# A change to a kernel

A Trainium2 kernel in raw Bass. Each change is traced through the code before it is run; then its result is given, and at the end why.

## The inputs

From the reference program:

~~~python
kernel_name = 'mk_prb_d1_jaxref_r8_77c25b'
~~~

The reference program's inputs, by name, type and shape:

~~~text
L0_attn_source: float32 [32, 256, 128]
L0_attn_Wq: float32 [16, 128, 64]
L0_attn_bq: float32 [16, 64]
L0_attn_Wk: float32 [16, 128, 64]
L0_attn_bk: float32 [16, 64]
L0_attn_Wv: float32 [16, 128, 64]
L0_attn_bv: float32 [16, 64]
L0_attn_Wc: float32 [1024, 128]
L0_attn_bc: float32 [128]
L0_ffn_gate_w: float32 [8, 128]
L0_ffn_gate_b: float32 [8]
L0_ffn_w1: float32 [8, 256, 128]
L0_ffn_b1: float32 [8, 256]
L0_ffn_w3: float32 [8, 256, 128]
L0_ffn_b3: float32 [8, 256]
L0_ffn_w2: float32 [8, 128, 128]
L0_ffn_b2: float32 [8, 128]
L0_ffn_sw1: float32 [256, 128]
L0_ffn_sb1: float32 [256]
L0_ffn_sw3: float32 [256, 128]
L0_ffn_sb3: float32 [256]
L0_ffn_sw2: float32 [128, 128]
L0_ffn_sb2: float32 [128]
~~~

## The kernel

This version passes the check below. Parts that the changes do not touch are left out, as marked.

~~~python
from contextlib import ExitStack
import numpy as np
import concourse.bass as bass
from concourse import mybir
ALU = mybir.AluOpType
ACT = mybir.ActivationFunctionType
AX = mybir.AxisListType
F32 = mybir.dt.float32
F32R = mybir.dt.float32r
I32 = mybir.dt.int32
U32 = mybir.dt.uint32
P = 128
H, DK = 16, 64
PAIRS = H // 2
STEPS = PAIRS
E = 8
NE = E + 1
LIMIT = 7.0
ALPHA = 1.702
EPS = 1e-5
MASKED = -1e30
GROUP = 4
HALVES = 2
FIRST_R, END_R = 6, 30
R_PER_SEQ = STEPS - 2
def is_int(v):
    return isinstance(v, int)
def units_before(b):
    if is_int(b) and b <= FIRST_R:
        return 2 * b
    if is_int(b) and b > END_R:
        return 2 * FIRST_R + STEPS * (END_R - FIRST_R) + 2 * (b - END_R)
    return STEPS * b - (STEPS - 2) * FIRST_R
def adds_before(b):
    if is_int(b):
        if b <= FIRST_R:
            return max(b - 1, 0)
        n = FIRST_R - 1 + 1 + 3
        if b <= END_R:
            return n + 7 * (b - FIRST_R - 1)
        n += 7 * (END_R - FIRST_R - 1) + 4
        return n + (b - END_R - 1)
    return 7 * b + (FIRST_R + 3 - 7 * (FIRST_R + 1))
def add_index_of_seq(b):
    late = 3 if not is_int(b) or FIRST_R <= b < END_R else 0
    return adds_before(b + 1) + late
def add_index_of_tile(b, j):
    if j >= 3:
        return adds_before(b + 1) + j - 3
    late = 0 if is_int(b) and b == FIRST_R else 3
    return adds_before(b) + late + 1 + j
# ... lines 52 to 56 left out
        there = not is_int(b) or 0 <= b < end
        self.shared = there and s < 2
        self.routed = there and s >= 2 and routing
        self.there = self.shared or self.routed
        self.tt, self.j, self.b = s, s - 2, b
# ... lines 62 to 66 left out
def build(nc, source, Wq, bq, Wk, bk, Wv, bv, Wc, bc, gate_w, gate_b, w1, b1, w3, b3, w2, b2,
          sw1, sb1, sw3, sb3, sw2, sb2, out):
    B, L, D = source.shape
    assert D == P and L == 2 * P
    KT = L // P
    TILES = B * KT
    TOKENS = TILES * P
    GROUPS = TILES // GROUP
    HT = TILES // HALVES
    RT = 2 * HT + E
    assert RT * HALVES == R_PER_SEQ * (END_R - FIRST_R)
    SCALE = float(DK) ** -0.5
    QCOLS = [L - P * kt for kt in range(KT)]
    QOFF = [sum(QCOLS[:kt]) for kt in range(KT)]
    SW = sum(QCOLS)
    HALF_SEQS = B // HALVES
    SMALL, CONSTS = 6, 7
    RT_CHOSEN, RT_STEPS = 25, 52
    x_rows = source.rearrange("b l d -> (b l) d")
    out_rows = out.rearrange("b l d -> (b l) d")
    xnT_dram = nc.dram_tensor("xnT_dram", (B, P, 2 * L), F32).ap()
    xn_dram = nc.dram_tensor("xn_dram", (TOKENS + P, P), F32).ap()
    sum_dram = nc.dram_tensor("sum_dram", (TOKENS + P, P), F32).ap()
    slots_dram = [nc.dram_tensor(f"slots_dram{h}", (P * RT, 2), I32).ap() for h in range(HALVES)]
    ctx = ExitStack()
    with ctx:
        def sb(name, shape, dt=F32):
            return ctx.enter_context(nc.sbuf_tensor(name, shape, dt))
        def ps(name):
            return ctx.enter_context(nc.psum_tensor(name, [P, 512], F32))
        def sem(name):
            return ctx.enter_context(nc.semaphore(name))
        ident = sb("ident", [P, P])
# ... lines 100 to 102 left out
        before = sb("before", [P, P], F32R)
# ... lines 104 to 144 left out
        pairs = sb("pairs", [P, HALVES, 2, HT, 2], I32)
        slot_row = sb("slot_row", [P, HALVES, 2, HT], U32)
        tile_e = sb("tile_e", [P, RT])
        tile_expert = sb("tile_expert", [P, HALVES * RT], I32)
        slots = sb("slots", [P, HALVES * RT, 2], I32)
# ... lines 150 to 160 left out
        xu = sb("xu", [P, 2, P])
        xuT = [sb(f"xuT{part}", [P, 2, P], F32R) for part in range(2)]
# ... lines 163 to 171 left out
        p_qk, p_v, p_s0, p_s1, p_o, p_acc, p_h, p_t = [ps(n) for n in
            ("p_qk", "p_v", "p_s0", "p_s1", "p_o", "p_acc", "p_h", "p_t")]
# ... lines 174 to 192 left out
        slots_init = sem("slots_init")
# ... lines 194 to 207 left out
        rt = sem("rt")
        gate_sub = sem("gate_sub")
        gate_exp = sem("gate_exp")
        counted = sem("counted")
        scattered = sem("scattered")
        slots_in = sem("slots_in")
        xT_in = [sem(f"xT_in{i}") for i in range(2)]
        qk_proj = sem("qk_proj")
        qk_ready = sem("qk_ready")
# ... lines 217 to 220 left out
        v_proj = sem("v_proj")
        v_scaled = sem("v_scaled")
        av_done = sem("av_done")
        heads_ready = sem("heads_ready")
# ... lines 225 to 229 left out
        xuT_done = sem("xuT_done")
        xuT_hi = sem("xuT_hi")
        xuT_lo = sem("xuT_lo")
# ... lines 233 to 241 left out
        aT_ready = sem("aT_ready")
        yu_done = sem("yu_done")
        yu_ready = sem("yu_ready")
        out_stored = sem("out_stored")
        waits_apart = sem("waits_apart")
        def apart(eng):
            eng.sem_inc(waits_apart, 1)
        def unit(b, s):
            return Unit(b, s, B)
        def group_at(b, s, late):
            if not is_int(b):
                return None
            k = STEPS * b + s - late
            g = k // 2 + 1
            return g if k >= 0 and k % 2 == 0 and g < GROUPS else None
        def half_at(b, s, late):
            if not is_int(b):
                return None
            for h in range(HALVES):
                if STEPS * b + s == 2 * (GROUPS // HALVES * (h + 1) - 2) + 3 + late:
                    return h
            return None
        def w13_raw(e):
            return raw[:, 2 + e % 2, 0:4 * P].rearrange("p (w u d) -> p w u d", w=2, u=2)
        def w2_raw():
            return raw[:, 0:2, :].rearrange("p a b -> p (a b)")[:, 0:NE * P].rearrange("p (e f) -> p e f", e=NE)
# ... lines 268 to 270 left out
        def main_loop(eng, sequence):
            for i in range(FIRST_R // 2 + 1):
                for par in range(2):
                    sequence(i, par)
            with eng.Fori(FIRST_R // 2 + 1, END_R // 2) as i:
                for par in range(2):
                    sequence(i, par)
            for i in range(END_R // 2, B // 2):
                for par in range(2):
                    sequence(i, par)
        @block.sync
        def _(sp):
# ... lines 283 to 297 left out
            def load_x(g):
                sp.dma_start(xg[:, g % 2], x_rows[g * GROUP * P:(g + 1) * GROUP * P].rearrange("(t p) d -> p t d", p=P)).then_inc(xg_in[g % 2], 16)
# ... lines 300 to 325 left out
            def store_xn(g):
                sp.wait_ge(xn_done, g + 1)
                sp.dma_start(xn_dram[g * GROUP * P:(g + 1) * GROUP * P].rearrange("(t p) d -> p t d", p=P), xg[:, g % 2]).then_inc(xn_stored[g % 2], 16)
            def store_xnT(g):
                sp.wait_ge(xnT_lo, g + 1)
                for part in range(2):
                    n = GROUP // KT
                    dst = xnT_dram[g * n:(g + 1) * n].rearrange("s p (a l) -> p s a l", a=2)[:, :, part]
                    sp.dma_start(dst, xnT[part][:, g % 2].bitcast(F32).rearrange("p (s l) -> p s l", l=L)).then_inc(xnT_stored[g % 2], 16)
            def load_seq(b, par):
                sp.dma_start(xT[par][:, :, :].bitcast(F32).rearrange("p a l -> p (a l)"),
                             xnT_dram[bass.ds(b, 1)].rearrange("s p n -> (s p) n")).then_inc(xT_in[par], 16)
            def copy_out(lo, hi):
                def rows(t):
                    return t[lo:hi].rearrange("(a r) d -> a (r d)", a=P)
                sp.dma_start(rows(out_rows), rows(sum_dram)).then_inc(out_stored, 16)
            store_xn(0)
            store_xnT(0)
            sp.wait_ge(xnT_stored[0], 32)
            load_seq(0, 0)
# ... lines 346 to 349 left out
            for b in range(FIRST_R):
                for s in range(STEPS):
# ... lines 352 to 358 left out
                    g = group_at(b, s, 1)
                    if g is not None:
                        store_xnT(g)
                    h = half_at(b, s, 6)
                    if h is not None:
                        sp.wait_ge(scattered, 16 * 2 * HT * (h + 1))
                        sp.dma_start(slots[:, h * RT:(h + 1) * RT, :].rearrange("p j c -> p (j c)"),
                                     slots_dram[h].rearrange("(p j) c -> p (j c)", p=P)).then_inc(slots_in, 16)
                sp.wait_ge(qk_proj, PAIRS * (b + 1))
                g = (b + 2) // (GROUP // KT)
                sp.wait_ge(xnT_stored[g % 2], 32 * (g // 2 + 1))
                load_seq(b + 2, b % 2)
            def reload(i0, i1):
                with sp.Fori(i0, i1) as i:
                    for par in range(2):
                        sp.wait_ge(qk_proj, PAIRS * (2 * i + par + 1))
                        apart(sp)
                        load_seq(2 * i + par + 2, par)
            last = RT - 1
# ... lines 378 to 389 left out
        def _(pool):
            for t in (b13, bvr, b2r):
                pool.memset(t[:, :].bitcast(F32), 0.0).then_inc(zeroed, 1)
            pool.memset(ident[:, :], 0.0).then_inc(zeroed, 1)
            pool.memset(mask[:, :], 0.0).then_inc(zeroed, 1)
            pool.memset(before_f[:, :], 1.0).then_inc(zeroed, 1)
# ... lines 396 to 400 left out
            pool.affine_select(out=before_f[:, :], in_=before_f[:, :], compare_op=ALU.is_ge, fill=0.0,
                               base=-1, pattern=[[1, P]], channel_multiplier=-1).then_inc(consts, 1)
            pool.iota(token_no[:, :], [[P, TILES]], base=0, channel_multiplier=1).then_inc(consts, 1)
            pool.iota(tile_no[:, :], [[1, RT]], base=0, channel_multiplier=0,
                      allow_small_or_imprecise_dtypes=True).then_inc(consts, 1)
            empty = raw[:, 2, 0:2 * RT].bitcast(I32).rearrange("p (j c) -> p j c", c=2)
            pool.wait_ge(wT_done, NE)
            pool.iota(empty[:, :, 0], [[0, RT]], base=TOKENS, channel_multiplier=1).then_inc(consts, 1)
            pool.memset(empty[:, :, 1], 0).then_inc(consts, 1)
            pool.wait_ge(consts, CONSTS)
            for h in range(HALVES):
                pool.dma_start(slots_dram[h].rearrange("(p j) c -> p (j c)", p=P), empty.rearrange("p j c -> p (j c)")).then_inc(slots_init, 16)
            def scatter_slots(h):
                pool.wait_ge(slots_init, 16 * HALVES)
                pool.wait_ge(rt, RT_STEPS * (h + 1))
                for c in range(2):
                    for t in range(HT):
                        pool.indirect_dma_start(
                            out=slots_dram[h][:, :], out_offset=bass.IndirectOffsetOnAxis(ap=slot_row[:, h, c, t:t + 1], axis=0),
                            in_=pairs[:, h, c, t, :], in_offset=None).then_inc(scattered, 16)
            def gather(u):
                if is_int(u.r) and u.r in (0, RT):
                    pool.wait_ge(slots_in, 16 * (u.r // RT + 1))
                if not is_int(u.r) and u.j == 0:
                    pool.wait_ge(slots_in, 16 * HALVES)
                if not is_int(u.r) or u.r >= R_PER_SEQ:
                    pool.wait_ge(added, 16 * (add_index_of_tile(u.b - 1, u.j) + 1))
                pool.tensor_copy(slot[:, u.j, :], slots[:, bass.ds(u.r, 1), :].rearrange("p a c -> p (a c)")).then_inc(slot_ready, 1)
                if not is_int(u.r) or u.r >= 2:
                    pool.wait_ge(xuT_done, u.r - 1)
                    apart(pool)
                pool.wait_ge(slot_ready, u.r + 1)
                apart(pool)
                pool.indirect_dma_start(out=xu[:, u.j % 2, :], out_offset=None, in_=xn_dram[:, :],
                                        in_offset=bass.IndirectOffsetOnAxis(ap=slot[:, u.j, 0:1].bitcast(U32), axis=0)).then_inc(xu_in[u.j % 2], 16)
            def before_add(n):
                if is_int(n) and n == 0:
                    pool.wait_ge(sum_init, 16 * 6)
                else:
                    pool.wait_ge(added, 16 * n)
                    apart(pool)
            def add_tile(u):
                pool.wait_ge(yu_ready, u.r + 1)
                apart(pool)
                before_add(add_index_of_tile(u.b, u.j))
                pool.indirect_dma_start(out=sum_dram[:, :], out_offset=bass.IndirectOffsetOnAxis(ap=slot[:, u.j, 0:1].bitcast(U32), axis=0),
                                        in_=yu[:, u.q, :], in_offset=None, compute_op=ALU.add).then_inc(added, 16)
            def add_seq(b, par):
                pool.wait_ge(y_ready, b + 1)
                apart(pool)
                before_add(add_index_of_seq(b))
                pool.dma_start(sum_dram[bass.ds(b * L, L)].rearrange("(t p) d -> p t d", p=P), yout[par][:, :, :],
                               accum_op=ALU.add).then_inc(added, 16)
            def sequence(i, par):
                b = 2 * i + par
                for s in range(STEPS):
                    h = half_at(b, s, 5)
                    if h is not None:
                        scatter_slots(h)
                    nxt = unit(b, s + 2)
                    if s + 2 < STEPS and nxt.routed:
                        gather(nxt)
                    u = unit(b, s - 3)
                    if u.routed:
                        add_tile(u)
                    if s == 3 and not (is_int(b) and b == 0):
                        add_seq(b - 1, 1 - par)
# ... lines 468 to 470 left out
        def _(act):
            for i in range(3):
                act.wait_ge(raw_qkv_in, 48)
                act.activation(wqkv[0][:, i, :], raw[:, i, :], ACT.Copy).then_inc(qkv_hi, 1)
            def load_stats(g):
                act.dma_start(xs[:, g % 2], x_rows[g * 2 * GROUP * P:(g + 1) * 2 * GROUP * P].rearrange("(t p) d -> p t d", p=P)).then_inc(xs_in[g % 2], 16)
            for e in range(NE):
# ... lines 478 to 482 left out
                for w in range(2):
                    act.activation(w13[0][:, (4 * e + 2 * w) * P:(4 * e + 2 * w + 2) * P].rearrange("p (two j) -> p two j", two=2),
                                   p_s[e % 2][:, 2 * P * w:2 * P * (w + 1)].rearrange("p (j two) -> p two j", two=2),
                                   ACT.Copy).then_inc(wT_hi, 1)
            for k, bank in enumerate((p_o, p_h, p_t)):
                n = min(4, NE - 4 * k)
                act.wait_ge(wT_done, NE + k + 1)
                act.activation(w2T[:, 4 * k * P:(4 * k + n) * P], bank[:, 0:n * P], ACT.Copy, scale=0.5).then_inc(w2T_ready, 1)
            act.activation(gateT[0][:, :], p_t[:, P:P + E], ACT.Copy).then_inc(wT_hi, 1)
            act.wait_ge(moments_done, 1)
            act.activation(rstd[:, :], rstd[:, :], ACT.Sqrt).then_inc(std_done, 1)
            def split_xnT(g):
                act.wait_ge(xnT_done, g + 1)
                if g >= 2:
                    act.wait_ge(xnT_stored[g % 2], 32 * (g // 2))
                act.activation(xnT[0][:, g % 2, :], p_t[:, :], ACT.Copy).then_inc(xnT_hi, 1)
            def copy_logits(g):
                act.wait_ge(gate_done, g + 1)
                act.activation(logits[:, g * GROUP:(g + 1) * GROUP, :].rearrange("p t e -> p (t e)"), p_t[:, 0:GROUP * E],
                               ACT.Copy).then_inc(logits_ready, 1)
            def qk_evac(b, p):
                act.wait_ge(qk_proj, PAIRS * b + p + 1)
                for j in range(2):
                    ins = act.activation(qk[:, p % 2, j, :], p_qk[:, j * L:(j + 1) * L], ACT.Identity, bias=bqk[:, j, p:p + 1])
                ins.then_inc(qk_ready, 1)
            def exps(b, p, hh):
                if hh == 0 and not (is_int(b) and b == 0 and p < 2):
                    act.wait_ge(av_done, PAIRS * b + p - 1)
                act.wait_ge(masked, 2 * (PAIRS * b + p) + hh + 1)
                for kt in range(KT):
                    cols = slice(QOFF[kt], QOFF[kt] + QCOLS[kt])
                    ins = act.activation(probs[:, p % 2, hh, cols], masked_s[:, p % 2, hh, cols], ACT.Exp,
                                         bias=neg_max[:, p % 2, hh, kt:kt + 1], scale=-1.0,
                                         accum_out=denom[:, p % 2, kt, hh:hh + 1])
                ins.then_inc(probs_ready, 1)
            def heads_evac(b, p):
                act.wait_ge(av_done, PAIRS * b + p + 1)
                if not (is_int(b) and b == 0 and p < 2):
                    act.wait_ge(wc_done, PAIRS * b + p - 1)
                act.activation(headsT[:, p % 2, :], p_o[:, 0:L], ACT.Copy).then_inc(heads_ready, 1)
            def split_xu(u):
                act.wait_ge(xuT_done, u.r + 1)
                act.activation(xuT[0][:, u.q, :], p_t[:, 0:P], ACT.Copy).then_inc(xuT_hi, 1)
            def copy_h1(u):
                act.wait_ge(h_done, u.n + 1)
                act.activation(h1[:, u.q, :], p_h[:, 0:2 * P], ACT.Copy).then_inc(h1_copied, 1)
            def tanh(u):
                act.wait_ge(g_ready, u.n + 1)
                act.activation(th[:, u.q, :], gmin[:, u.q, :], ACT.Tanh, scale=ALPHA / 2).then_inc(tanh_done, 1)
            def evac_aT(u):
                act.wait_ge(aT_done, u.n + 1)
                act.activation(aT[:, u.q, :], p_t[:, P:2 * P], ACT.Copy).then_inc(aT_ready, 1)
            def weigh(u):
                act.wait_ge(yu_done, u.r + 1)
                if not is_int(u.r) or u.r >= 2:
                    b, j = (u.b, u.j - 2) if u.j >= 2 else (u.b - 1, u.j + R_PER_SEQ - 2)
                    act.wait_ge(added, 16 * (add_index_of_tile(b, j) + 1))
                act.activation(yu[:, u.q, :], p_t[:, 2 * P:3 * P], ACT.Copy, scale=weight_of_slot[:, u.j, :]).then_inc(yu_ready, 1)
            def sequence(i, par):
                b = 2 * i + par
                for s in range(STEPS):
                    g = group_at(b, s, 1)
                    if g is not None:
                        split_xnT(g)
                    g = group_at(b, s, 2)
                    if g is not None:
                        copy_logits(g)
                    u = unit(b, s + 1)
                    if s + 1 < STEPS and u.routed:
                        split_xu(u)
                    exps(b, s, 0)
                    if unit(b, s - 1).there:
                        evac_aT(unit(b, s - 1))
                    exps(b, s, 1)
                    if unit(b, s).there:
                        copy_h1(unit(b, s))
                    if s + 1 < PAIRS:
                        qk_evac(b, s + 1)
                    elif not (is_int(b) and b == B - 1):
                        qk_evac(b + 1, 0)
                    if unit(b, s).there:
                        tanh(unit(b, s))
                    if unit(b, s - 2).routed:
                        weigh(unit(b, s - 2))
                    if not (is_int(b) and b == 0 and s == 0):
                        heads_evac(*((b, s - 1) if s else (b - 1, PAIRS - 1)))
                    h = half_at(b, s, 1)
                    if h is not None:
                        act.wait_ge(gate_sub, h + 1)
                        act.activation(score[:, :, :], score[:, :, :], ACT.Exp).then_inc(gate_exp, 1)
# ... lines 573 to 578 left out
        def _(pe):
            def three(dst, stat, mov, start, stop, **kw):
                pe.matmul(dst, stat[0], mov[0], start=start, stop=False, **kw)
                pe.matmul(dst, stat[1], mov[0], start=False, stop=False, **kw)
                return pe.matmul(dst, stat[0], mov[1], start=False, stop=stop, **kw)
# ... lines 584 to 599 left out
            def wait_turned(b, s):
                if STEPS * b + s >= 2:
                    pe.wait_ge(aT_ready, units_before(b) + min(max(s - 1, 0), 2))
            def turn_xn(g, b, s):
                pe.wait_ge(xn_done, g + 1)
                if g >= 1:
                    pe.wait_ge(logits_ready, g)
                wait_turned(b, s)
                for t in range(GROUP):
                    ins = pe.transpose(p_t[:, t * P:(t + 1) * P], xg[:, g % 2, t, :], ident[:, :])
                ins.then_inc(xnT_done, 1)
            def gate(g, b, s):
                pe.wait_ge(xnT_lo, g + 1)
                wait_turned(b, s)
                for t in range(GROUP):
                    cols = slice(t * P, (t + 1) * P)
                    ins = three(p_t[:, t * E:(t + 1) * E], [xnT[k][:, g % 2, cols] for k in range(2)],
                                [gateT[k][:, :] for k in range(2)], start=True, stop=True, skip_group_check=True)
                ins.then_inc(gate_done, 1)
            def count_tokens(h, b):
                pe.wait_ge(hgl_done, units_before(b + 1))
                pe.wait_ge(rt, RT_STEPS * h + RT_CHOSEN)
                m = chosen[:, :, :].rearrange("p t e -> p (t e)")
                pe.matmul(p_h[:, 0:HT * E], before[:, :], m, start=True, stop=True, skip_group_check=True)
                pe.matmul(p_h[:, HT * E:2 * HT * E], ones[:, :], m, start=True, stop=True, skip_group_check=True).then_inc(counted, 1)
            def turn_xu(u):
                pe.wait_ge(xu_in[u.j % 2], 16 * ((u.r - u.j % 2) // 2 + 1) if is_int(u.r) else 8 * (u.r - u.j % 2) + 16)
                if not is_int(u.r) or u.r >= 1:
                    pe.wait_ge(yu_ready, outs_before(u))
                pe.wait_ge(aT_ready, units_before(u.b) + (u.tt - 2))
                pe.transpose(p_t[:, 0:P], xu[:, u.j % 2, :], ident[:, :]).then_inc(xuT_done, 1)
            def outs_before(u):
                base = R_PER_SEQ * (u.b - FIRST_R)
                s = u.tt - 1
                return base - 1 if s == 1 else base + max(s - 4, 0)
            def unit_in(u, par):
                if not (is_int(u.n) and u.n == 0):
                    pe.wait_ge(hgl_done, u.n)
                for h in range(HALVES):
                    if u.tt == 0 and is_int(u.b) and half_at(u.b - 1, 2, 3) == h:
                        pe.wait_ge(rt, RT_STEPS * (h + 1))
                if u.shared:
                    stat = [xT[par][:, k, u.tt * P:(u.tt + 1) * P] for k in range(2)]
                    w, bias = [w[:, E * 4 * P:] for w in w13], b13[:, E * 4 * P:]
                else:
                    pe.wait_ge(xuT_lo, u.r + 1)
                    stat = [xuT[k][:, u.q, :] for k in range(2)]
                    at = bass.ds(expert[u.j] * (4 * P), 4 * P)
                    w, bias = [w[:, at] for w in w13], b13[:, at]
                three(p_h[:, :], stat, w, start=True, stop=False)
                pe.matmul(p_h[:, :], ones2[:, :], bias, start=False, stop=True).then_inc(h_done, 1)
            def unit_turn(u, b, s):
                pe.wait_ge(a_ready, u.n + 1)
                g = group_at(b, s, 1)
                if g is not None:
                    pe.wait_ge(xnT_lo, g + 1)
                g = group_at(b, s, 2)
                if g is not None:
                    pe.wait_ge(logits_ready, g + 1)
                nxt = unit(b, s + 1)
                if s + 1 < STEPS and nxt.routed:
                    pe.wait_ge(xuT_lo, nxt.r + 1)
                if unit(b, s - 3).routed:
                    pe.wait_ge(yu_ready, unit(b, s - 3).r + 1)
                pe.transpose(p_t[:, P:2 * P], act_a[:, u.q, :], ident[:, :]).then_inc(aT_done, 1)
            def unit_out(u, b, s):
                pe.wait_ge(aT_ready, u.n + 1)
                nxt = unit(b, s - 1)
                if nxt.there:
                    pe.wait_ge(aT_ready, nxt.n + 1)
                if u.shared:
                    pe.matmul(p_acc[:, u.tt * P:(u.tt + 1) * P], aT[:, u.q, :], w2T[:, E * P:], start=False, stop=False,
                              skip_group_check=True)
                else:
                    at = bass.ds(expert[u.j] * P, P)
                    dst = p_t[:, 2 * P:3 * P]
                    pe.matmul(dst, aT[:, u.q, :], w2T[:, at], start=True, stop=False, skip_group_check=True)
                    pe.matmul(dst, ones2[:, :], b2r[:, at], start=False, stop=True, skip_group_check=True).then_inc(yu_done, 1)
            def project_qk(b, p, par):
                if p == 0:
                    pe.wait_ge(xT_in[par], 16 * ((b - par) // 2 + 1) if is_int(b) else 8 * (b - par) + 16)
                if not (is_int(b) and b == 0 and p == 0):
                    pe.wait_ge(qk_ready, PAIRS * b + p)
                for j in range(2):
                    ins = three(p_qk[:, j * L:(j + 1) * L], [w[:, j, p * P:(p + 1) * P] for w in wqkv],
                                [xT[par][:, k, :] for k in range(2)], start=True, stop=True)
                ins.then_inc(qk_proj, 1)
            def scores(b, p):
                pe.wait_ge(qk_ready, PAIRS * b + p + 1)
                for hh in range(2):
                    if not (is_int(b) and b == 0 and p == 0):
                        pe.wait_ge(masked, 2 * (PAIRS * b + p) + hh - 1)
                    rows = slice(DK * hh, DK * (hh + 1))
                    for kt in range(KT):
                        ins = pe.matmul(p_s[hh][:, QOFF[kt]:QOFF[kt] + QCOLS[kt]],
                                        qk[rows, p % 2, 1, kt * P:(kt + 1) * P], qk[rows, p % 2, 0, kt * P:L],
                                        start=True, stop=True, skip_group_check=True)
                    ins.then_inc(scores_done, 1)
            def project_v(b, g, par):
                if not (is_int(b) and b == 0 and g == 0):
                    pe.wait_ge(v_scaled, PAIRS * b + 2 * g)
                cols = slice(g * 2 * P, (g + 1) * 2 * P)
                for kt in range(KT):
                    dst = p_v[:, kt * 2 * P:(kt + 1) * 2 * P]
                    three(dst, [xT[par][:, k, kt * P:(kt + 1) * P] for k in range(2)],
                          [w[:, 2, cols] for w in wqkv], start=True, stop=False)
                    ins = pe.matmul(dst, ones2[:, :], bvr[:, cols], start=False, stop=True)
                ins.then_inc(v_proj, 1)
            def values(b, p):
                pe.wait_ge(v_scaled, PAIRS * b + p + 1)
                if not (is_int(b) and b == 0 and p == 0):
                    pe.wait_ge(heads_ready, PAIRS * b + p)
                for kt in range(KT):
                    for hh in range(2):
                        rows = slice(DK * hh, DK * (hh + 1))
                        ins = pe.matmul(p_o[rows, kt * P:L], vs[:, p % 2, kt, rows],
                                        probs[:, p % 2, hh, QOFF[kt]:QOFF[kt] + QCOLS[kt]],
                                        start=(kt == 0), stop=(kt == KT - 1), skip_group_check=True)
                ins.then_inc(av_done, 1)
            def out_projection(b, p):
                pe.wait_ge(heads_ready, PAIRS * b + p + 1)
                if p == 0 and not (is_int(b) and b == 0):
                    pe.wait_ge(y_ready, b)
                for tt in range(KT):
                    ins = pe.matmul(p_acc[:, tt * P:(tt + 1) * P], headsT[:, p % 2, tt * P:(tt + 1) * P], wc[:, p, :],
                                    start=(p == 0 and tt == 0), stop=False, skip_group_check=True)
                ins.then_inc(wc_done, 1)
            def pair_before(b, s, late):
                if s >= late:
                    return b, s - late
                return None if is_int(b) and b == 0 else (b - 1, s - late + PAIRS)
            expert = [None] * R_PER_SEQ
            def load_expert(r, j):
                expert[j] = pe.value_load(tile_expert[0:1, bass.ds(r, 1)], min_val=0, max_val=E - 1)
            def sequence(i, par):
                b = 2 * i + par
                r0 = R_PER_SEQ * (b - FIRST_R)
                for s in range(STEPS):
                    g = group_at(b, s, 1)
                    if g is not None:
                        turn_xn(g, b, s)
                    g = group_at(b, s, 2)
                    if g is not None:
                        gate(g, b, s)
                    h = half_at(b, s, 3)
                    if h is not None:
                        count_tokens(h, b)
                    nxt = unit(b, s + 1)
                    if s + 1 < STEPS and nxt.routed:
                        if is_int(nxt.r) and nxt.r % RT == 0:
                            pe.wait_ge(rt, RT_STEPS * (nxt.r // RT + 1))
                        turn_xu(nxt)
                    scores(b, s)
                    if unit(b, s - 1).there:
                        unit_turn(unit(b, s - 1), b, s)
                    u = unit(b, s)
                    if u.routed:
                        load_expert(u.r, u.j)
                    if u.there:
                        unit_in(u, par)
                    if s % 2 == 0:
                        project_v(b, s // 2, par)
                    if s + 1 < PAIRS:
                        project_qk(b, s + 1, par)
                    elif not (is_int(b) and b == B - 1):
                        project_qk(b + 1, 0, 1 - par)
                    if pair_before(b, s, 2):
                        out_projection(*pair_before(b, s, 2))
                    u = unit(b, s - 2)
                    if u.there:
                        if u.routed and s < 2:
                            load_expert(u.r, u.j)
                        unit_out(u, b, s)
                    if pair_before(b, s, 1):
                        values(*pair_before(b, s, 1))
            turn_xn(0, 0, 0)
            gate(0, 0, 0)
            pe.wait_ge(weights_ready, 3)
            pe.wait_ge(bias_in, 16 * 8)
            pe.wait_ge(small_in, 16 * SMALL)
            pe.wait_ge(logits_ready, 1)
            project_qk(0, 0, 0)
            main_loop(pe, sequence)
            out_projection(B - 1, PAIRS - 2)
            values(B - 1, PAIRS - 1)
            out_projection(B - 1, PAIRS - 1)
        @block.vector
        def _(dve):
# ... lines 788 to 798 left out
            def by_parity(t, k):
                return t[:, :].rearrange("p (j two) -> p two j", two=2) if k == 0 else t[:, :]
            def as_parity(t, k):
                return t[:, :].rearrange("p (two j) -> p two j", two=2) if k == 0 else t[:, :]
            for k in range(3):
                dve.tensor_copy(as_parity(bias_rows[1][k], k), by_parity(bias_rows[0][k], k)).then_inc(bias_hi, 1)
            for k in range(3):
                dve.wait_ge(bias_hi, k + 1)
                dve.tensor_tensor(as_parity(bias_rows[2][k], k), by_parity(bias_rows[0][k], k), as_parity(bias_rows[1][k], k).bitcast(F32),
                                  ALU.subtract).then_inc(bias_lo, 1)
            for i in range(3):
                dve.wait_ge(qkv_hi, i + 1)
# ... lines 811 to 816 left out
            def statistics(g):
                dve.wait_ge(xs_in[g % 2], 16 * (g // 2 + 1))
                for t in range(2 * GROUP):
                    ins = dve.bn_stats(stats[:, g % 2, t, :], xs[:, g % 2, t, :])
                ins.then_inc(stats_done, 1)
                dve.wait_ge(stats_done, g + 1)
                for t in range(2 * GROUP):
                    ins = dve.bn_aggr(moments[:, 2 * GROUP * g + t, :], stats[:, g % 2, t, :])
                return ins
# ... lines 826 to 828 left out
                    def halves(t):
                        return t[:, (4 * e + 2 * w) * P:(4 * e + 2 * w + 2) * P].rearrange("p (two j) -> p two j", two=2)
# ... lines 831 to 844 left out
            def normalise(g):
                dve.wait_ge(xg_in[g % 2], 16 * (g // 2 + 1))
                for t in range(GROUP):
                    n = g * GROUP + t
                    ins = dve.tensor_scalar(xg[:, g % 2, t, :], xg[:, g % 2, t, :], moments[:, n, 0:1], rstd[:, n:n + 1],
                                            ALU.subtract, ALU.mult)
                ins.then_inc(xn_done, 1)
            def split_xnT(g):
                dve.wait_ge(xnT_hi, g + 1)
                if g >= 2:
                    dve.wait_ge(xnT_stored[g % 2], 32 * (g // 2))
                dve.tensor_tensor(xnT[1][:, g % 2, :], p_t[:, :], xnT[0][:, g % 2, :].bitcast(F32), ALU.subtract).then_inc(xnT_lo, 1)
            k = [0]
            def then(ins):
                k[0] += 1
                ins.then_inc(rt, 1)
                dve.wait_ge(rt, k[0])
            def over_experts(t):
                return t[:, :].unsqueeze(2).to_broadcast([P, HT, E])
            def subtract_max(h):
                lg = logits[:, h * HT:(h + 1) * HT, :]
                dve.wait_ge(logits_ready, GROUPS // HALVES * (h + 1))
                then(dve.tensor_reduce(red[0][:, :], lg, AX.X, ALU.max))
                dve.tensor_tensor(score[:, :, :], lg, over_experts(red[0]), ALU.subtract).then_inc(gate_sub, 1)
# ... lines 869 to 920 left out
            def mask_and_max(b, p):
                for hh in range(2):
                    if hh == 0 and not (is_int(b) and b == 0 and p < 2):
                        dve.wait_ge(probs_ready, 2 * (PAIRS * b + p - 1))
                        apart(dve)
                    dve.wait_ge(scores_done, 2 * (PAIRS * b + p) + hh + 1)
                    apart(dve)
                    for kt in range(KT):
                        cols = slice(QOFF[kt], QOFF[kt] + QCOLS[kt])
                        ins = dve.tensor_tensor_reduce(out=masked_s[:, p % 2, hh, cols], in0=p_s[hh][:, cols],
                                                       in1=mask[:, 0:QCOLS[kt]], scale=-SCALE, scalar=-MASKED,
                                                       op0=ALU.add, op1=ALU.min, accum_out=neg_max[:, p % 2, hh, kt:kt + 1])
                    ins.then_inc(masked, 1)
            def scale_values(b, p):
                dve.wait_ge(probs_ready, 2 * (PAIRS * b + p) + 2)
                dve.reciprocal(rdenom[:, p % 2], denom[:, p % 2]).then_inc(rdenom_done, 1)
                dve.wait_ge(rdenom_done, PAIRS * b + p + 1)
                dve.wait_ge(v_proj, PAIRS // 2 * b + p // 2 + 1)
                if not (is_int(b) and b == 0 and p < 2):
                    dve.wait_ge(av_done, PAIRS * b + p - 1)
                dve.tensor_tensor(vs[:, p % 2].rearrange("p t (h k) -> p t h k", h=2),
                                  p_v[:, :].rearrange("p (t h k) -> p t h k", t=KT, h=4)[:, :, 2 * (p % 2):2 * (p % 2) + 2, :],
                                  rdenom[:, p % 2].unsqueeze(3).to_broadcast([P, KT, 2, DK]), ALU.mult).then_inc(v_scaled, 1)
            def split_xu(u):
                dve.wait_ge(xuT_hi, u.r + 1)
                dve.tensor_tensor(xuT[1][:, u.q, :], p_t[:, 0:P], xuT[0][:, u.q, :].bitcast(F32), ALU.subtract).then_inc(xuT_lo, 1)
            def unit_product(u):
                dve.wait_ge(h1_copied, u.n + 1)
                dve.tensor_tensor(hgl[:, u.q, :], p_h[:, 2 * P:4 * P], h1[:, u.q, :], ALU.mult).then_inc(hgl_done, 1)
                dve.wait_ge(hgl_done, u.n + 1)
                dve.tensor_scalar(gmin[:, u.q, :], hgl[:, u.q, 0:P], LIMIT, None, ALU.min).then_inc(g_ready, 1)
                dve.tensor_scalar(lclip[:, u.q, :], hgl[:, u.q, P:2 * P], LIMIT, -LIMIT, ALU.min, ALU.max).then_inc(l_ready, 1)
            def unit_gate(u):
                dve.wait_ge(tanh_done, u.n + 1)
                dve.scalar_tensor_tensor(out=tg[:, u.q, :], in0=th[:, u.q, :], scalar=1.0, in1=gmin[:, u.q, :],
                                         op0=ALU.add, op1=ALU.mult).then_inc(tg_done, 1)
                dve.wait_ge(tg_done, u.n + 1)
                if not (is_int(u.n) and u.n < 2):
                    dve.wait_ge(aT_done, u.n - 1)
                dve.scalar_tensor_tensor(out=act_a[:, u.q, :], in0=lclip[:, u.q, :], scalar=1.0, in1=tg[:, u.q, :],
                                         op0=ALU.add, op1=ALU.mult).then_inc(a_ready, 1)
            def finish(b, par):
                dve.wait_ge(wc_done, PAIRS * (b + 1))
                if not (is_int(b) and b < 2):
                    dve.wait_ge(added, 16 * (add_index_of_seq(b - 2) + 1))
                dve.tensor_tensor(yout[par][:, :, :], p_acc[:, 0:L].rearrange("p (t d) -> p t d", t=KT),
                                  out_bias[:, 2, :].unsqueeze(1).to_broadcast([P, KT, P]), ALU.add).then_inc(y_ready, 1)
            def sequence(i, par):
                b = 2 * i + par
                for s in range(STEPS):
                    g = group_at(b, s, 1)
                    if g is not None:
                        split_xnT(g)
                    if s + 1 < STEPS and unit(b, s + 1).routed:
                        split_xu(unit(b, s + 1))
                    if s == 2 and not (is_int(b) and b == 0):
                        finish(b - 1, 1 - par)
                    mask_and_max(b, s)
                    if unit(b, s).there:
                        unit_product(unit(b, s))
                    scale_values(b, s)
                    if unit(b, s).there:
                        unit_gate(unit(b, s))
                    g = group_at(b, s, 0)
                    if g is not None:
                        normalise(g)
                    for late, stage in ((0, subtract_max), (2, choose), (3, place)):
                        h = half_at(b, s, late)
                        if h is not None:
                            stage(h)
# ... lines 991 to 994 left out
_INS = ["source", "Wq", "bq", "Wk", "bk", "Wv", "bv", "Wc", "bc"], ["gate_w", "gate_b", "w1", "b1", "w3", "b3", "w2", "b2",
        "sw1", "sb1", "sw3", "sb3", "sw2", "sb2"]
def kernel(**inputs):
    import numpy as np
    import concourse.bacc as bacc
    from concourse.bass_utils import run_bass_kernel_spmd
    nc = bacc.Bacc("TRN2", target_bir_lowering=False, num_devices=1)
    names = [f"L0_attn_{n}" for n in _INS[0]] + [f"L0_ffn_{n}" for n in _INS[1]]
    arrays = {f"in_{n}": np.ascontiguousarray(inputs[n]) for n in names}
    args = [nc.dram_tensor(n, a.shape, F32, kind="ExternalInput").ap() for n, a in arrays.items()]
    out = nc.dram_tensor("out_0", arrays["in_L0_attn_source"].shape, F32, kind="ExternalOutput").ap()
    build(nc, *args, out)
    return run_bass_kernel_spmd(nc, [arrays], core_ids=[0]).results[0]["out_0"]
~~~

## The check

Each version is built for the chip and then run in the instruction-level simulator with its race detector on. The run must end, and the outputs must be finite and agree with the reference within bounds. A version can fail by a data race, a semaphore race, a deadlock, NaN or inf, wrong values, a read of memory that it has not written, or a refusal by the build. The simulator fills memory that was never written with NaN and refuses most reads of bytes that still belong to an earlier tile.

## Change 1, to the kernel above

~~~diff
--- before.py
+++ after.py
@@ -80,6 +80,8 @@
     QOFF = [sum(QCOLS[:kt]) for kt in range(KT)]
     SW = sum(QCOLS)
     HALF_SEQS = B // HALVES
+    SCATTERS = 5
+    SCATTER_STEPS = -(-2 * HT // SCATTERS)
     SMALL, CONSTS = 6, 7
     RT_CHOSEN, RT_STEPS = 25, 52
     x_rows = source.rearrange("b l d -> (b l) d")
@@ -209,7 +211,7 @@
         gate_sub = sem("gate_sub")
         gate_exp = sem("gate_exp")
         counted = sem("counted")
-        scattered = sem("scattered")
+        scattered = [sem(f"scattered{h}") for h in range(HALVES)]
         slots_in = sem("slots_in")
         xT_in = [sem(f"xT_in{i}") for i in range(2)]
         qk_proj = sem("qk_proj")
@@ -339,6 +341,10 @@
                 def rows(t):
                     return t[lo:hi].rearrange("(a r) d -> a (r d)", a=P)
                 sp.dma_start(rows(out_rows), rows(sum_dram)).then_inc(out_stored, 16)
+            def load_slots(h):
+                sp.wait_ge(scattered[h], 16 * 2 * HT)
+                sp.dma_start(slots[:, h * RT:(h + 1) * RT, :].rearrange("p j c -> p (j c)"),
+                             slots_dram[h].rearrange("(p j) c -> p (j c)", p=P)).then_inc(slots_in, 16)
             store_xn(0)
             store_xnT(0)
             sp.wait_ge(xnT_stored[0], 32)
@@ -359,19 +365,18 @@
                     g = group_at(b, s, 1)
                     if g is not None:
                         store_xnT(g)
-                    h = half_at(b, s, 6)
+                    h = half_at(b, s, 4 + SCATTER_STEPS)
                     if h is not None:
-                        sp.wait_ge(scattered, 16 * 2 * HT * (h + 1))
-                        sp.dma_start(slots[:, h * RT:(h + 1) * RT, :].rearrange("p j c -> p (j c)"),
-                                     slots_dram[h].rearrange("(p j) c -> p (j c)", p=P)).then_inc(slots_in, 16)
-                sp.wait_ge(qk_proj, PAIRS * (b + 1))
+                        load_slots(h)
+                sp.wait_ge(v_proj, PAIRS // 2 * (b + 1))
                 g = (b + 2) // (GROUP // KT)
                 sp.wait_ge(xnT_stored[g % 2], 32 * (g // 2 + 1))
                 load_seq(b + 2, b % 2)
+            load_slots(HALVES - 1)
             def reload(i0, i1):
                 with sp.Fori(i0, i1) as i:
                     for par in range(2):
-                        sp.wait_ge(qk_proj, PAIRS * (2 * i + par + 1))
+                        sp.wait_ge(v_proj, PAIRS // 2 * (2 * i + par + 1))
                         apart(sp)
                         load_seq(2 * i + par + 2, par)
             last = RT - 1
@@ -410,14 +415,15 @@
             pool.wait_ge(consts, CONSTS)
             for h in range(HALVES):
                 pool.dma_start(slots_dram[h].rearrange("(p j) c -> p (j c)", p=P), empty.rearrange("p j c -> p (j c)")).then_inc(slots_init, 16)
-            def scatter_slots(h):
-                pool.wait_ge(slots_init, 16 * HALVES)
-                pool.wait_ge(rt, RT_STEPS * (h + 1))
-                for c in range(2):
-                    for t in range(HT):
-                        pool.indirect_dma_start(
-                            out=slots_dram[h][:, :], out_offset=bass.IndirectOffsetOnAxis(ap=slot_row[:, h, c, t:t + 1], axis=0),
-                            in_=pairs[:, h, c, t, :], in_offset=None).then_inc(scattered, 16)
+            def scatter_slots(h, part):
+                if part == 0:
+                    pool.wait_ge(slots_init, 16 * HALVES)
+                    pool.wait_ge(rt, RT_STEPS * (h + 1))
+                for n in range(part * SCATTERS, min((part + 1) * SCATTERS, 2 * HT)):
+                    c, t = divmod(n, HT)
+                    pool.indirect_dma_start(
+                        out=slots_dram[h][:, :], out_offset=bass.IndirectOffsetOnAxis(ap=slot_row[:, h, c, t:t + 1], axis=0),
+                        in_=pairs[:, h, c, t, :], in_offset=None).then_inc(scattered[h], 16)
             def gather(u):
                 if is_int(u.r) and u.r in (0, RT):
                     pool.wait_ge(slots_in, 16 * (u.r // RT + 1))
@@ -454,9 +460,10 @@
             def sequence(i, par):
                 b = 2 * i + par
                 for s in range(STEPS):
-                    h = half_at(b, s, 5)
-                    if h is not None:
-                        scatter_slots(h)
+                    for part in range(SCATTER_STEPS):
+                        h = half_at(b, s, 4 + part)
+                        if h is not None:
+                            scatter_slots(h, part)
                     nxt = unit(b, s + 2)
                     if s + 2 < STEPS and nxt.routed:
                         gather(nxt)
@@ -522,7 +529,7 @@
                 act.activation(headsT[:, p % 2, :], p_o[:, 0:L], ACT.Copy).then_inc(heads_ready, 1)
             def split_xu(u):
                 act.wait_ge(xuT_done, u.r + 1)
-                act.activation(xuT[0][:, u.q, :], p_t[:, 0:P], ACT.Copy).then_inc(xuT_hi, 1)
+                act.activation(xuT[0][:, u.q, :], p_o[:, L:L + P], ACT.Copy).then_inc(xuT_hi, 1)
             def copy_h1(u):
                 act.wait_ge(h_done, u.n + 1)
                 act.activation(h1[:, u.q, :], p_h[:, 0:2 * P], ACT.Copy).then_inc(h1_copied, 1)
@@ -547,19 +554,19 @@
                     g = group_at(b, s, 2)
                     if g is not None:
                         copy_logits(g)
+                    if s + 1 < PAIRS:
+                        qk_evac(b, s + 1)
+                    elif not (is_int(b) and b == B - 1):
+                        qk_evac(b + 1, 0)
+                    exps(b, s, 0)
                     u = unit(b, s + 1)
                     if s + 1 < STEPS and u.routed:
                         split_xu(u)
-                    exps(b, s, 0)
                     if unit(b, s - 1).there:
                         evac_aT(unit(b, s - 1))
                     exps(b, s, 1)
                     if unit(b, s).there:
                         copy_h1(unit(b, s))
-                    if s + 1 < PAIRS:
-                        qk_evac(b, s + 1)
-                    elif not (is_int(b) and b == B - 1):
-                        qk_evac(b + 1, 0)
                     if unit(b, s).there:
                         tanh(unit(b, s))
                     if unit(b, s - 2).routed:
@@ -622,16 +629,10 @@
                 m = chosen[:, :, :].rearrange("p t e -> p (t e)")
                 pe.matmul(p_h[:, 0:HT * E], before[:, :], m, start=True, stop=True, skip_group_check=True)
                 pe.matmul(p_h[:, HT * E:2 * HT * E], ones[:, :], m, start=True, stop=True, skip_group_check=True).then_inc(counted, 1)
-            def turn_xu(u):
+            def turn_xu(u, b, s):
                 pe.wait_ge(xu_in[u.j % 2], 16 * ((u.r - u.j % 2) // 2 + 1) if is_int(u.r) else 8 * (u.r - u.j % 2) + 16)
-                if not is_int(u.r) or u.r >= 1:
-                    pe.wait_ge(yu_ready, outs_before(u))
-                pe.wait_ge(aT_ready, units_before(u.b) + (u.tt - 2))
-                pe.transpose(p_t[:, 0:P], xu[:, u.j % 2, :], ident[:, :]).then_inc(xuT_done, 1)
-            def outs_before(u):
-                base = R_PER_SEQ * (u.b - FIRST_R)
-                s = u.tt - 1
-                return base - 1 if s == 1 else base + max(s - 4, 0)
+                pe.wait_ge(heads_ready, PAIRS * b + s - 1)
+                pe.transpose(p_o[:, L:L + P], xu[:, u.j % 2, :], ident[:, :]).then_inc(xuT_done, 1)
             def unit_in(u, par):
                 if not (is_int(u.n) and u.n == 0):
                     pe.wait_ge(hgl_done, u.n)
@@ -656,9 +657,6 @@
                 g = group_at(b, s, 2)
                 if g is not None:
                     pe.wait_ge(logits_ready, g + 1)
-                nxt = unit(b, s + 1)
-                if s + 1 < STEPS and nxt.routed:
-                    pe.wait_ge(xuT_lo, nxt.r + 1)
                 if unit(b, s - 3).routed:
                     pe.wait_ge(yu_ready, unit(b, s - 3).r + 1)
                 pe.transpose(p_t[:, P:2 * P], act_a[:, u.q, :], ident[:, :]).then_inc(aT_done, 1)
@@ -705,8 +703,10 @@
                           [w[:, 2, cols] for w in wqkv], start=True, stop=False)
                     ins = pe.matmul(dst, ones2[:, :], bvr[:, cols], start=False, stop=True)
                 ins.then_inc(v_proj, 1)
-            def values(b, p):
+            def values(b, p, turned):
                 pe.wait_ge(v_scaled, PAIRS * b + p + 1)
+                if turned:
+                    pe.wait_ge(xuT_lo, turned.r + 1)
                 if not (is_int(b) and b == 0 and p == 0):
                     pe.wait_ge(heads_ready, PAIRS * b + p)
                 for kt in range(KT):
@@ -744,34 +744,34 @@
                     h = half_at(b, s, 3)
                     if h is not None:
                         count_tokens(h, b)
-                    nxt = unit(b, s + 1)
-                    if s + 1 < STEPS and nxt.routed:
-                        if is_int(nxt.r) and nxt.r % RT == 0:
-                            pe.wait_ge(rt, RT_STEPS * (nxt.r // RT + 1))
-                        turn_xu(nxt)
                     scores(b, s)
+                    u, out_u, nxt = unit(b, s), unit(b, s - 2), unit(b, s + 1)
+                    if s + 1 == STEPS or not nxt.routed:
+                        nxt = None
+                    if u.routed:
+                        if is_int(u.r) and u.r % RT == 0:
+                            pe.wait_ge(rt, RT_STEPS * (u.r // RT + 1))
+                        load_expert(u.r, u.j)
+                    if out_u.routed and s < 2:
+                        load_expert(out_u.r, out_u.j)
+                    if nxt:
+                        turn_xu(nxt, b, s)
                     if unit(b, s - 1).there:
                         unit_turn(unit(b, s - 1), b, s)
-                    u = unit(b, s)
-                    if u.routed:
-                        load_expert(u.r, u.j)
                     if u.there:
                         unit_in(u, par)
                     if s % 2 == 0:
                         project_v(b, s // 2, par)
-                    if s + 1 < PAIRS:
-                        project_qk(b, s + 1, par)
+                    if s + 2 < PAIRS:
+                        project_qk(b, s + 2, par)
                     elif not (is_int(b) and b == B - 1):
-                        project_qk(b + 1, 0, 1 - par)
+                        project_qk(b + 1, s + 2 - PAIRS, 1 - par)
                     if pair_before(b, s, 2):
                         out_projection(*pair_before(b, s, 2))
-                    u = unit(b, s - 2)
-                    if u.there:
-                        if u.routed and s < 2:
-                            load_expert(u.r, u.j)
-                        unit_out(u, b, s)
+                    if out_u.there:
+                        unit_out(out_u, b, s)
                     if pair_before(b, s, 1):
-                        values(*pair_before(b, s, 1))
+                        values(*pair_before(b, s, 1), nxt)
             turn_xn(0, 0, 0)
             gate(0, 0, 0)
             pe.wait_ge(weights_ready, 3)
@@ -779,9 +779,10 @@
             pe.wait_ge(small_in, 16 * SMALL)
             pe.wait_ge(logits_ready, 1)
             project_qk(0, 0, 0)
+            project_qk(0, 1, 0)
             main_loop(pe, sequence)
             out_projection(B - 1, PAIRS - 2)
-            values(B - 1, PAIRS - 1)
+            values(B - 1, PAIRS - 1, None)
             out_projection(B - 1, PAIRS - 1)
         @block.vector
         def _(dve):
@@ -943,7 +944,7 @@
                                   rdenom[:, p % 2].unsqueeze(3).to_broadcast([P, KT, 2, DK]), ALU.mult).then_inc(v_scaled, 1)
             def split_xu(u):
                 dve.wait_ge(xuT_hi, u.r + 1)
-                dve.tensor_tensor(xuT[1][:, u.q, :], p_t[:, 0:P], xuT[0][:, u.q, :].bitcast(F32), ALU.subtract).then_inc(xuT_lo, 1)
+                dve.tensor_tensor(xuT[1][:, u.q, :], p_o[:, L:L + P], xuT[0][:, u.q, :].bitcast(F32), ALU.subtract).then_inc(xuT_lo, 1)
             def unit_product(u):
                 dve.wait_ge(h1_copied, u.n + 1)
                 dve.tensor_tensor(hgl[:, u.q, :], p_h[:, 2 * P:4 * P], h1[:, u.q, :], ALU.mult).then_inc(hgl_done, 1)
@@ -971,11 +972,11 @@
                     g = group_at(b, s, 1)
                     if g is not None:
                         split_xnT(g)
-                    if s + 1 < STEPS and unit(b, s + 1).routed:
-                        split_xu(unit(b, s + 1))
                     if s == 2 and not (is_int(b) and b == 0):
                         finish(b - 1, 1 - par)
                     mask_and_max(b, s)
+                    if s + 1 < STEPS and unit(b, s + 1).routed:
+                        split_xu(unit(b, s + 1))
                     if unit(b, s).there:
                         unit_product(unit(b, s))
                     scale_values(b, s)
~~~

### Trace

1. Hunks in order.
- Constants: `SCATTERS = 5`, `SCATTER_STEPS`.
- `scattered` becomes one semaphore per half.
- SP: `load_slots(h)` is a function. Half 0 loads at lateness 4 + SCATTER_STEPS, half 1 after the `FIRST_R` loop. `load_seq` waits on `v_proj` instead of `qk_proj`, also in `reload`.
- Pool: the scatter is cut into parts of five.
- ACT: `split_xu` reads `p_o[:, L:L + P]`. `qk_evac` moves before `exps(b, s, 0)`, and `split_xu` moves after it.
- PE: `turn_xu` writes `p_o[:, L:L + P]` and waits on `heads_ready`. `outs_before` and the `yu_ready`/`aT_ready` waits go. `unit_turn` loses its `xuT_lo` wait, `values` gains one. `load_expert` and the `rt` wait move. `project_qk` runs one pair further ahead, with an extra call in the prologue.
- DVE: `split_xu` reads `p_o` and moves behind `mask_and_max`.

2. Sizes. R_PER_SEQ = 6, so RT * 2 = 6 * 24 and RT = 72. Then HT = 32, TILES = 64, B = 32, GROUPS = 16. SCATTER_STEPS = ceil(64/5) = 13. `half_at` matches position 8b+s = 15 + 16h + late. One more semaphore is added, and no SBUF or PSUM.

3. Scatter coverage. Half 0 has parts at positions 19 to 31, half 1 at 35 to 47. Parts 0 to 11 issue 60 scatters and part 12 issues n = 60..63, so each half totals 64 and 16 * 64 = 1024 on its own semaphore. `c, t = divmod(n, HT)` gives the old order. Part 0 waits for `rt` at 52(h+1); the DVE runs `place` at position 18 or 34, one before the Pool's 19 or 35. Could DVE need a Pool add behind that wait? At (4,2) `finish(3)` needs `added` for sequence 1, issued by the Pool at (2,3). No cycle. The sources `pairs[:, h]` and `slot_row[:, h]` are indexed by half, so half 1 does not overwrite half 0 while its scatters are late. The body of `place` is left out.

4. Slot loads. Half 0: 15+17 = 32, (4,0), inside `range(FIRST_R)`. Half 1: 48 = (6,0), outside it, so the loop does not issue it and `load_slots(HALVES - 1)` issues it once. Its wait needs the Pool at (5,7). SP has by then loaded sequences 6 and 7, so neither PE nor Pool starves. `gather` of r = 0 comes at (6,0), waits 16, and reads `slots` column 0. b = 6 and 7 use r = 0..11, all half 0; from b = 8 on the wait is 32.

5. Can half 1's increments meet the wait for 16 in `slots_in`? Both loads share that semaphore. Half 0 is issued at (4,0), half 1 only after the last scatter of (5,7), and SP does not wait on half 0's completion between them. So nothing printed strictly orders load 0's completion before load 1's increments. Before the change the loads were issued at positions 21 and 37. The change alters distance, not structure: load 0 has two whole sequences to land. This stays as a residual risk.

6. `xT` reuse. Readers of xT[par] for b: `project_qk(b, p)`, now last at s = 5 (p = 7); `unit_in` at s = 0, 1; `project_v(b, 3)` at s = 6. The last is project_v, which brings `v_proj` to 4(b+1). The Trainium skill's TensorE page says matmuls start and complete in program order, so that count covers all readers. With the old `qk_proj` wait, p = 7 at s = 5 would precede project_v; the new wait avoids it. Lines 378 to 389 are left out. `project_qk(b+1, 0)` at s = 6 waits on `xT_in[1-par]`, loaded after sequence b-1's v_proj. p = 1 at s = 7 follows it.

7. `qk` and `p_qk`. PE step s issues pair s+2 and waits `qk_ready` 8b+s+2, which is ACT's evacuation of pair s+1 at the start of ACT step s. Thus `p_qk` is free. The evacuation of pair s+1 writes `qk[(s+1)%2]`, whose last reader is `scores(b, s-1)`. Its `qk_proj` count comes from project_qk(b, s+1), issued in step s-1 after those scores. Closed. First trip: the prologue issues pairs 0 and 1, and pair 1 waits for `qk_ready` 1; ACT's call for pair 0 lies in left-out lines, since `sequence` starts with pair 1. Last: b = 31 issues p = 7 at s = 5 and nothing at 6, 7; ACT evacuates pair 7 at s = 6. Counts agree.

8. `turn_xu` in bank `p_o`, columns 256..383. At PE step s, `heads_ready` 8b+s-1 means the evacuation of pair s-2 is done, and pair s-2 is the latest `values` issued. First case (6,1): 48, all heads through (5,7). Previous readers of the turned columns: `values(b, s-2, ...)` in step s-1 waited for `xuT_lo` of the previous tile, which follows `xuT_hi`. So no ACT or DVE read is open. After the transpose, `values(b, s-1, nxt)` waits `xuT_lo` nxt.r+1 before touching the bank. ACT's `heads_evac` needs that `values`, so it does not meet the DVE read either. In s = 0 and s = 7 `nxt` is None.

9. Does the transpose break accumulation in `p_o`? `values` runs kt 0 (start) and kt 1 with no transpose between, on columns 0..255. Clearing bits between groups costs no partial sum, and stored turned data has already been read. The destination is fp32, 128 columns, one bank: legal.

10. The removed waits. `unit_turn` writes `p_t[P:2P]`: the previous aT read is covered by its `a_ready` wait, since ACT issues `evac_aT` of unit s-2 before the `tanh` of unit s-1 that `a_ready` follows; the yu read by `yu_ready` for unit s-3. `unit_out` waits `aT_ready` for unit s-1 before writing `p_t[2P:3P]`. At b = 30, s = 0..2, `unit_turn` waits yu of (29,5), (29,6), (29,7). No bank overlap remains.

11. `xuT` slot. Unit s+1 replaces unit s-1, whose `unit_in` was issued in step s-1, before `turn_xu` in step s; ACT and DVE wait on that transpose. The order of DVE and ACT around it does not matter.

12. Experts. r = 0 waits `rt` 52 immediately before its load. At s < 2 `out_u` (j = 4 or 5) is loaded before use; at s >= 4 expert[s-4] was loaded at s-2. Later halves are covered by PE's `rt` 104 wait in `unit_in` at b = 5. Three registers live at once, as earlier.

13. Deadlock. Step s: scores → mask hh 0 → `exps(b,s,0)` → ACT `split_xu` needs `turn_xu`, which needs `heads_ready` from ACT step s-1 and `xu_in` from Pool step s-1. The Pool's gather there waits for a turn in PE step s-2. DVE `split_xu` follows mask hh 1, whose scores precede `turn_xu` on PE. `values` at the end waits for it. ACT's earlier `qk_evac` needs only PE step s-1. PE project_qk needs ACT's start of step s. `heads_evac(b, s-2)` needs `values` of step s-1, and `weigh` in ACT step s-1 needs an add of Pool step s-2. No cycle.

14. Weighing. The riskiest new access is the transpose into `p_o` beside the value sums; `pe.wait_ge(heads_ready, PAIRS * b + s - 1)` and the `xuT_lo` wait in `values` close it. The `slots_in` count and the unseen SP tail remain small risks. The forecast is a pass.

Verdict before the run: it passes the check (chance of passing: 82 in 100).

### Result

The version failed with a semaphore race.

~~~text
SemaphoreRace: SP (I-263) increments semaphore 144:slots_in from 16 to 32 and is not ordered after Pool (I-774)'s wait for it >= 16, which can be met by SP (I-255) (incremented it to 16) and also by this update: on hardware the wait may pass after either.
~~~

## Trying a fix

Step 5 found this fault. SP (I-255) is the half 0 load, SP (I-263) the half 1 load, and Pool (I-774) the `gather` wait for `slots_in` >= 16. The second load must follow the first load's completion, so `load_slots` needs a wait.

~~~diff
--- before.py
+++ after.py
@@ -343,4 +343,6 @@
                 sp.dma_start(rows(out_rows), rows(sum_dram)).then_inc(out_stored, 16)
             def load_slots(h):
+                if h:
+                    sp.wait_ge(slots_in, 16 * h)
                 sp.wait_ge(scattered[h], 16 * 2 * HT)
                 sp.dma_start(slots[:, h * RT:(h + 1) * RT, :].rearrange("p j c -> p (j c)"),
~~~

SP now issues the half 1 load only after `slots_in` has reached 16. Only the half 0 load can supply that count, so the increments to 32 are ordered after all those the Pool's wait counted. The half 0 load needs only half 0's scatters, so the new wait closes no cycle, and no count changes. The remaining risk is a second fault that this message hid, in the moved turns, the `p_o` bank or the unseen SP tail. Chance of passing: 83 in 100.

The patched version passed the check.

The run confirms that the added `slots_in` wait clears the race, and the check finds no second fault behind it; the patched version was not run on a chip. The first try says "The second load must follow the first load's completion", which is too strict: a semaphore for each load, as change 1 gives to the scatters, would also do and needs no order between the loads. The patch cures the fault and keeps the two slot loads from being in flight at once.

## Why change 1 failed

A wait for at least a count is sound against an uncounted increment when that increment is ordered after the wait, or after the increments that the wait counted. Load 1's increments had neither order: SP issued it without waiting for load 0, and the scatters that it did wait for are issued by the Pool before its wait for 16, not after it.

In the passing kernel load 1 stood at position 37, eleven positions before the Pool's wait at 48.

The Trainium skill's DMA page says that two DMAs in flight on one semaphore can fill a count before the first has landed. The chip hazard is therefore real in principle, but load 0 has sixteen positions to land, and no run shows a stale slot.

The trace in hindsight. Step 5 found the exact pair and closed it wrongly with "The change alters distance, not structure: load 0 has two whole sequences to land." It took the passing kernel to mean an equal verdict. It did not ask where load 1's update falls relative to the Pool's wait, although step 4 already had "Its wait needs the Pool at (5,7)", one position before the wait for 16.

Step 14 then ranked the `p_o` transpose as the riskiest access and left `slots_in` as a small risk. The positions and totals in steps 2 to 4 hold.

To carry over. When a change moves an instruction that increments a shared semaphore, place its increment beside every wait that is meant to be met without it, and look for what orders it after that wait or after the increments the wait counts. Distance in the schedule, or a pass at the old distance, does not order them.
